# A change to a kernel

A Trainium2 kernel in raw Bass for eight cores. Each change is traced through the code before it is run; then its result is given, and at the end why.

## The inputs

From the reference program:

~~~python
kernel_name = 'mk_xattn_ffn_d2_seqx_r8_b441b2'
~~~

The reference program's inputs, by name, type and shape, before any split over the cores:

~~~text
x: float32 [16, 64, 512]
ctx_4096: float32 [16, 64, 512]
pos_BxS2: int32 [16, 64]
mask_BxSxS2_ik0: int32 [16, 64, 64]
L0_xattn_Wq: float32 [512, 4096]
L0_xattn_Wk: float32 [512, 1024]
L0_xattn_Wv: float32 [512, 1024]
L0_xattn_Wo: float32 [4096, 512]
L0_ffn_w_gate: float32 [256, 512]
L0_ffn_s_wgate: float32 [256]
L0_ffn_w_up: float32 [256, 512]
L0_ffn_s_wup: float32 [256]
L0_ffn_w_down: float32 [512, 256]
L0_ffn_s_wdown: float32 [512]
L0_ffn_inv_gate: float32 [512]
L0_ffn_inv_up: float32 [512]
L0_ffn_inv_inter: float32 [256]
L1_xattn_Wq: float32 [1536, 512]
L1_xattn_Wk: float32 [384, 512]
L1_xattn_Wv: float32 [384, 512]
L1_xattn_Wo: float32 [512, 1536]
L1_ffn_gate: float32 [8, 16]
L1_ffn_kernel: float32 [512, 512]
L1_ffn_bias: float32 [512]
L1_ffn_lora_A: float32 [16, 32, 512]
L1_ffn_lora_B: float32 [16, 512, 32]
L1_ffn_lora_A_shared: float32 [32, 512]
L1_ffn_lora_B_shared: float32 [512, 32]
~~~

## The kernel

This version passes the check below. Parts that the changes do not touch are left out, as marked.

~~~python
from contextlib import ExitStack
import concourse.bass as bass
from concourse import mybir
P = 128
F32 = mybir.dt.float32
F32R = mybir.dt.float32r
BF16 = mybir.dt.bfloat16
I32 = mybir.dt.int32
U32 = mybir.dt.uint32
ALU = mybir.AluOpType
ACT = mybir.ActivationFunctionType
AX = mybir.AxisListType.X
CORES = 8
B, S, E = 16, 64, 512
NB = B // CORES
KE = E // P
MAX_POS = 512
EPS = 1e-5
QMAX = 127.0
ROUND = 12582912.0
LIMIT = 10.0
INTER = 256
NLORA, RANK = 16, 32
HIDDEN = -1e18
D0, G0 = 128, 8
D1, G1 = 96, 4
HPG = 4
SCALE0, SCALE1 = float(D0) ** -0.5, float(D1) ** -0.5
THIRDS = 3
OUT_PARTS = 2
WARM_FIRST, WARM_X = 14, 5
WARM_STEP = 4
GROUPS = G0 + G1
RAW_SLOTS, RING_SLOTS = 9, 3
UNITS_SPLIT = (0, 1, 2, 3, 4, 5)
CHUNKS = [("K0", P, KE, E)]
OUT_LAG = 3
SIDE = ["V0", "K1", "V1"] + [f"o{_g}" for _g in range(G0)]
# ... lines 39 to 45 left out
NAMES = [c[0] for c in CHUNKS]
SHAPE = {c[0]: c[1:] for c in CHUNKS}
WHOLE = ["K0", "V0", "q0", "q1", "K1", "q2", "V1"] + [_n for _g in range(OUT_LAG, G0) for _n in (f"q{_g}", f"o{_g - OUT_LAG}") if _n not in [f"o{_u}" for _u in UNITS_SPLIT]]
WHOLE += [f"o{_u}" for _u in range(G0 - OUT_LAG, G0) if _u not in UNITS_SPLIT] + [f"r{_g}" for _g in range(G1)] + [f"p{_g}" for _g in range(G1)] + ["KN"]
KEPT = ["KX", "VX"]
RAWS = [n for n in NAMES if n not in KEPT]
SPLIT = [f"o{_u}" for _u in UNITS_SPLIT] + ["GU", "DN"]
FOLDED = ["A", "B"]
PARTS = [(n, h) for n in SPLIT for h in range(2)]
KEYS_QUERIES = ["K0", "q0", "q1", "K1"] + [f"q{g}" for g in range(2, G0)]
PROJ = [n for n in WHOLE if n[0] in "KVq" and n != "KN"] + ["KX", "VX", "KL", "r0", "VL", "r1", "r2", "r3"]
TURNS = ["KX", "inter", "x2", "KL", "r0", "r1", "r2", "r3", "x3"]
ROTATED = KEYS_QUERIES
STAGED = KEYS_QUERIES + ["KX", "KL", "r0", "r1", "r2", "r3"]
ROW_PARTS = [("inv_gate", E), ("inv_up", E), ("inv_inter", INTER), ("s_gate_up", 2 * INTER), ("s_down", E), ("bias", E)]
def row_at(part):
    at = 0
    for name, n in ROW_PARTS:
        if name == part:
            return at, n
        at += n
def need(eng, sem, value):
    if value > 0:
        eng.wait_ge(sem, value)
def build(nc, x, ctxT, pos, mask, table, rows, gcol, eye32, las, lbs, w, out):
    with ExitStack() as ctx:
        def sb(name, shape, dt=F32):
            return ctx.enter_context(nc.sbuf_tensor(name, shape, dt))
        def sem(name):
            return ctx.enter_context(nc.semaphore(name))
        def bank(name, n=1):
            return ctx.enter_context(nc.psum_tensor(name, [P, n, 512], F32))
# ... lines 78 to 82 left out
        x_f = sb("x_f", [P, KE, P])
        xres = sb("xres", [P, E])
        xn = sb("xn", [P, E])
# ... lines 86 to 91 left out
        sines = sb("sines", [P, 2, 512])
# ... lines 93 to 97 left out
        at_l = sb("at_l", [P, 2, HPG, P], F32R)
        pT = sb("pT", [P, 512])
        iq_int = sb("iq_int", [P, INTER], F32R)
        at = sb("at", [P, 2, HPG, P])
        q_int = sb("q_int", [P, 2, KE, P], F32R)
        ae = sb("ae", [P, KE, 2 * RANK])
        be = sb("be", [2 * RANK, E])
        ax = sb("ax", [2 * RANK, P])
        gates = sb("gates", [P, NLORA * RANK // P])
        eyes = sb("eyes", [P, RANK])
        row = {n: sb(f"row_{n}", [P, k]) for n, k in ROW_PARTS}
        stats = sb("stats", [P, 2, 6])
        mv = sb("mv", [P, 2])
        veps = sb("veps", [P, 1])
        rstd = sb("rstd", [P, 1])
# ... lines 113 to 120 left out
        amax = sb("amax", [P, 3])
        qscale = sb("qscale", [P, 3])
        rscale = sb("rscale", [P, 3])
# ... lines 124 to 126 left out
        ps_p = bank("ps_p")[:, 0, :]
        ps_a = bank("ps_a", 2)
        ps_y = bank("ps_y")[:, 0, :]
        raw_loaded = [[sem(f"raw_loaded{i}_{h}") for h in range(2)] for i in range(RAW_SLOTS)]
        k0_loaded = [sem(f"k0_loaded{k}") for k in range(KE)]
        kept_loaded = [[sem(f"kept_loaded{i}_{h}") for h in range(2)] for i in range(len(KEPT))]
        s = {n: sem(n) for n in [
            "ctx_loaded", "x_loaded", "pos_loaded", "mask_loaded", "rope_loaded", "lora_loaded", "stored",
            "raw_used", "down_used", "w_scaled", "w_hi", "w_lo",
            "ident_zero", "ident_ready", "mhalf_set", "pos_step", "mask_ready", "rope_turned", "rope_ready", "x0_turned", "x_copied",
            "x_copied_act", "proj_ready", "proj_taken0", "proj_taken1", "rotated", "x_half", "turn_ready", "turn_taken",
            "scores", "scores_taken", "rowmax", "negmax", "exps", "rinv", "probs", "probsT", "pT_taken",
            "attn", "at_lo", "ring_used", "at_taken", "at_taken_dve", "x_added", "ln_stats", "ln_aggr", "ln_veps", "ln_rstd", "x_normed",
            "weighted", "folded", "fold_mm", "fold_taken", "ax", "ax_copied", "x_biased", "y_final", "out_ready"]}
        f = {n: sem(f"ffn_{n}") for n in [
            "xb", "xs_gate", "xs_up", "amax", "scale", "rscale", "q_gate", "q_up", "qT_gate", "qT_up",
            "qT_gate_ok", "qT_up_ok", "gate_mm", "up_mm", "residual", "gate", "gate_s", "up", "sigmoid", "inter", "clipped", "xs_inter", "iq", "down"]}
        r_loaded = {n: sem(f"{n}_loaded") for n, _ in ROW_PARTS}
        taken = [s["proj_taken0"], s["proj_taken1"]]
        gate_xs, up_xs = sm[:, 0, :], sm[:, 1, :]
        xb = xn[:, 0:E // 2].bitcast(BF16)
        g_out, u_out = sines[:, 0, 0:INTER], sines[:, 0, INTER:2 * INTER]
        e_out, i_out = sines[:, 1, 0:INTER], sines[:, 1, INTER:2 * INTER]
        gs_out = xn[:, E // 2:E]
        inter_b = mask_add[:, 0:INTER // 2].bitcast(BF16)
        iqT_int = iq_int[:, :].rearrange("p (k n) -> p k n", k=INTER // P)
        k0T = kT[:, :].rearrange("p (g n) -> p g n", g=G0)
        k1T = kT[:, :].rearrange("p (g c n) -> p g c n", g=G1, c=2)
        def v1(t):
            return t[:, 0:NB * G1 * D1].rearrange("p (b n) -> p b n", b=NB)
        def raw_view(name):
            rows_, blocks, cols = SHAPE[name]
            at = kept[:, KEPT.index(name), :] if name in KEPT else raw[:, RAWS.index(name) % RAW_SLOTS, :]
            return at[0:rows_, 0:blocks * cols].rearrange("p (k n) -> p k n", k=blocks)
        def parts(name):
            rows_, blocks, cols = SHAPE[name]
            both = (t[0:rows_, SPLIT.index(name) % RING_SLOTS, 0:blocks * cols] for t in (ring_h, ring_l))
            return tuple(t.rearrange("p (k n) -> p k n", k=blocks) for t in both)
        def half(view, h):
            n = (view.shape[1] + 1) // 2
            return view[:, 0:n, :] if h == 0 else view[:, n:, :]
        def halves_done(name, h):
            return 2 * SPLIT.index(name) + h + 1
        def split_done(eng, name):
            eng.wait_ge(s["w_lo"], halves_done(name, 1))
        def proj(name, cols=512):
            return ps_proj[:, PROJ.index(name) % 2, 0:cols]
        def proj_free(eng, name):
            n = PROJ.index(name)
            need(eng, taken[n % 2], n // 2)
        def proj_ready(name):
            if name in WHOLE:
                return s["raw_used"], WHOLE.index(name) + 1
            return s["proj_ready"], ["KX", "VX", "KL", "VL"].index(name) + 1
        def proj_out(name):
            n = PROJ.index(name)
            return taken[n % 2], n // 2 + 1
        def staged_at(name):
            return staged[:, STAGED.index(name) % 2, :]
        def staged_free(eng, name):
            n = STAGED.index(name)
            if n >= 2:
                last = STAGED[n - 2]
                if last in ROTATED:
                    eng.wait_ge(s["rotated"], ROTATED.index(last) + 1)
                else:
                    eng.wait_ge(s["turn_ready"], TURNS.index(last) + 1)
        def scores_bank(u):
            return proj(f"r{G1 - 2}") if u == GROUPS - 1 else ps_s
        def x_halves():
            return [t[:, 0:E // 2].rearrange("p (k n) -> p k n", k=KE // 2) for t in (ps_t, ps_a[:, 1, :])]
        def gate_halves():
            return [t[:, 0:E // 2].rearrange("p (k n) -> p k n", k=KE // 2) for t in (ps_p, ps_s)]
        def out_parts(other=ps_y):
            n = E // OUT_PARTS
            return [(ps[:, 0:n], slice(n * i, n * i + n)) for i, ps in enumerate([ps_s, other])]
        def factor_A():
            return ps_t[:, 0:KE * RANK].rearrange("p (k n) -> p k n", k=KE)
# ... lines 205 to 220 left out
        def loaded(name, h):
            if name in KEPT:
                return kept_loaded[KEPT.index(name)][h], 16
            n = RAWS.index(name)
            return raw_loaded[n % RAW_SLOTS][h], 16 * (n // RAW_SLOTS + (n % RAW_SLOTS != 0))
        @block.sync
        def _(sp):
            sp.dma_start(pos_raw[:, :], pos).then_inc(s["pos_loaded"], 16)
            sp.dma_start(ctx_f[:, :, :], ctxT).then_inc(s["ctx_loaded"], 16)
            for k in range(KE):
                sp.dma_start(raw_view("K0")[:, k, :], w["K0"][:, k, :]).then_inc(k0_loaded[k], 16)
            sp.dma_start(xres[:, :], x).then_inc(s["x_loaded"], 16)
            for h in range(2):
                sp.dma_start(mask_raw[64 * h:64 * h + 64, :], mask).then_inc(s["mask_loaded"], 16)
            for name in NAMES[1:]:
                load_weight(sp, name)
                for part in {"GU": ["s_down"], "VX": ["inv_gate", "inv_up", "inv_inter", "s_gate_up"], "p3": ["bias"]}.get(name, []):
                    at, n = row_at(part)
                    sp.dma_start(row[part][:, :], rows[at:at + n].partition_broadcast(P)).then_inc(r_loaded[part], 16)
                if name == "B":
                    for dst, src in [(gates[:, :], gcol), (eyes[:, :], eye32), (be[RANK:2 * RANK, :], lbs),
                                     (ae[:, :, RANK:2 * RANK], las.rearrange("p (k n) -> p k n", k=KE))]:
                        sp.dma_start(dst, src).then_inc(s["lora_loaded"], 16)
            for n, (_, cc) in enumerate(out_parts()):
                sp.wait_ge(s["out_ready"], n + 1)
                sp.dma_start(out[:, cc], xres[:, cc]).then_inc(s["stored"], 16)
            sp.wait_ge(s["stored"], 16 * OUT_PARTS)
        def pe_whole(pe, job, name, src, which=(0, 1)):
            w_ = raw_view(name)
            n = SHAPE[name][2]
            for h in which:
                if h == 0:
                    proj_free(pe, job)
                pe.wait_ge(*loaded(name, h))
                for k in (2 * h, 2 * h + 1):
                    last = pe.matmul(proj(job, n), src[:, k, :], w_[:, k, :], start=k == 0, stop=k == KE - 1)
            if 1 in which:
                last.then_inc(s["raw_used"] if job in WHOLE else s["proj_ready"], 1)
        def pe_heads(pe, name, src, heads=range(HPG)):
            w_ = raw_view(name)
            for i in heads:
                for k in range(KE):
                    if i == 0 and k == 0:
                        proj_free(pe, name)
                    if i == 0 and name == "K0":
                        pe.wait_ge(k0_loaded[k], 16)
                    elif i == 0 and k % (KE // 2) == 0:
                        pe.wait_ge(*loaded(name, k // (KE // 2)))
                    last = pe.matmul(proj(name)[:, i * P:i * P + P], w_[:, k, i * P:i * P + P], src[:, k, :],
                                     start=k == 0, stop=k == KE - 1)
            if HPG - 1 in heads:
                last.then_inc(s["raw_used"], 1)
        def pe_turn(pe, name, pieces):
            n = TURNS.index(name)
            need(pe, s["turn_taken"], n)
            pe.wait_ge(s["ident_ready"], 1)
            for i, src in enumerate(pieces):
                last = pe.transpose(ps_t[0:src.shape[1], i * P:i * P + P], src, ident[:, :])
            last.then_inc(s["turn_ready"], 1)
        def pe_turn_staged(pe, name, dim):
            pe.wait_ge(*proj_out(name))
            pe_turn(pe, name, [staged_at(name)[:, i * dim:i * dim + dim] for i in range(4)])
        def pe_turn_x(pe, name, n):
            if name != "x0":
                need(pe, s["turn_taken"], TURNS.index(name))
            pe.wait_ge(s["ident_ready"], 1)
            for h, ps in enumerate(x_halves()):
                pe.wait_ge(s["x_normed"], 2 * (n - 1) + h + 1)
                for i in range(KE // 2):
                    k = KE // 2 * h + i
                    last = pe.transpose(ps[:, i, :], xn[:, k * P:k * P + P], ident[:, :])
                last.then_inc(s["x0_turned"] if name == "x0" else s["turn_ready"] if h else s["x_half"], 1)
        def x_copied(eng, n, h):
            if n == 1:
                eng.wait_ge(s["x_copied_act"], h + 1)
            else:
                eng.wait_ge(*((s["x_copied_act"], n + 1) if h else (s["x_copied"], n - 1)))
        def pe_scores(pe, u):
            if u < G0:
# ... lines 300 to 315 left out
        def pe_probsT(pe, u):
            pe.wait_ge(s["probs"], u + 1)
            need(pe, s["pT_taken"], u)
            for i in range(2 if u < G0 else 4):
                last = pe.transpose(ps_p[:, i * P:i * P + P], sm[:, u % 2, i * P:i * P + P], ident[:, :])
            last.then_inc(s["probsT"], 1)
# ... lines 322 to 337 left out
        def out_weights(u):
            return f"o{u}" if u < G0 else f"p{u - G0}"
        def pe_output(pe, u, blocks=range(HPG)):
            name = out_weights(u)
            n = SHAPE[name][1]
            pe.wait_ge(s["at_taken"], u + 1)
            need(pe, s["at_taken_dve"], u - G0 + 1)
            if u in UNITS_SPLIT:
                wh, wl = parts(name)
                for k in blocks:
                    pe.wait_ge(s["w_lo"], halves_done(name, k // 2))
                    pe.matmul(ps_y, at_h[:, u % 2, k, :], wh[:, k, :], start=False, stop=False)
                    pe.matmul(ps_y, at_h[:, u % 2, k, :], wl[:, k, :], start=False, stop=False)
                pe.wait_ge(s["at_lo"], UNITS_SPLIT.index(u) + 1)
                for k in blocks:
                    last = pe.matmul(ps_y, at_l[:, u % 2, k, :], wh[:, k, :], start=False, stop=u == G0 - 1 and k == n - 1)
                if n - 1 in blocks:
                    last.then_inc(s["ring_used"], 1)
                return
            for k in blocks:
                if k >= n:
                    continue
                if k % 2 == 0:
                    pe.wait_ge(*loaded(name, k // 2))
                last = pe.matmul(ps_y, at[:, u % 2, k, :], raw_view(name)[:, k, :], start=False, stop=u in (G0 - 1, GROUPS - 1) and k == n - 1)
            if n - 1 in blocks:
                last.then_inc(s["raw_used"], 1)
        def pe_side(pe, i, h):
            if i < OUT_LAG:
                pe_whole(pe, SIDE[i], SIDE[i], ctx_f, (h,))
            else:
                pe_output(pe, i - OUT_LAG, (2 * h, 2 * h + 1))
        def pe_fold(pe, name):
            n = FOLDED.index(name)
            if n == 0:
                pe.wait_ge(s["lora_loaded"], 64)
                pe.wait_ge(s["turn_taken"], TURNS.index("r3") + 1)
            need(pe, s["fold_taken"], n)
            pe.wait_ge(s["folded"], n + 1)
            if n:
                last = pe.matmul(ps_t[0:RANK, :], eyes[:, :], raw_view(name)[:, 0, :], start=True, stop=True)
            else:
                for k in range(KE):
                    last = pe.matmul(ps_t[:, k * RANK:k * RANK + RANK], raw_view(name)[:, 0, k * P:k * P + P], eyes[:, :], start=True, stop=True)
            last.then_inc(s["fold_mm"], 1)
        def pe_gate_up(pe, m, high, low):
            cc = slice(INTER * m, INTER * m + INTER)
            for k in range(KE):
                if m == 0 and k % (KE // 2) == 0:
                    pe.wait_ge(f["qT_gate_ok"], k // (KE // 2) + 1)
                pe.matmul(ps_a[:, m, 0:INTER], q_int[:, m, k, :], high[:, k, cc], start=k == 0, stop=False)
                last = pe.matmul(ps_a[:, m, 0:INTER], q_int[:, m, k, :], low[:, k, cc], start=False, stop=k == KE - 1)
            return last
        def pe_warm(pe, n, ps=ps_p):
            for _ in range(n):
                pe.matmul(ps[:, 0:P], ident[:, :], ident[:, :], start=True, stop=True)
        def pe_warm_after(pe, ps, *steps):
            for step, value in steps:
                pe.wait_ge(step, value)
                pe_warm(pe, WARM_STEP, ps)
        def pe_residual(pe):
            pe.matmul(ps_y, ident[:, :], xres[:, :], start=True, stop=False)
        @block.tensor
        def _(pe):
# ... lines 402 to 447 left out
            for h, ps in enumerate(gate_halves()):
                pe.wait_ge(f["q_gate"], h + 1)
                for i in range(KE // 2):
                    k = KE // 2 * h + i
                    last = pe.transpose(ps[:, i, :], gate_xs[:, k * P:k * P + P], ident[:, :])
                last.then_inc(f["qT_gate"], 1)
            pe.wait_ge(f["q_up"], 1)
            for k in range(KE):
                last = pe.transpose(ps_t[:, k * P:k * P + P], up_xs[:, k * P:k * P + P], ident[:, :])
            last.then_inc(f["qT_up"], 1)
            pe_gate_up(pe, 0, gu_h, gu_l).then_inc(f["gate_mm"], 1)
            pe.wait_ge(f["qT_up_ok"], 1)
            pe_gate_up(pe, 1, gu_h, gu_l).then_inc(f["up_mm"], 1)
            pe_whole(pe, "VX", "VX", ctx_f)
            pe.wait_ge(f["iq"], 1)
            pe_turn(pe, "inter", [gate_xs[:, k * P:k * P + P] for k in range(INTER // P)])
            dn_h, dn_l = parts("DN")
            split_done(pe, "DN")
            pe.wait_ge(s["turn_taken"], TURNS.index("inter") + 1)
            for n, (dst, cc) in enumerate(out_parts(ps_p)):
                for k in range(INTER // P):
                    pe.matmul(dst, iqT_int[:, k, :], dn_h[:, k, cc], start=k == 0, stop=False)
                    last = pe.matmul(dst, iqT_int[:, k, :], dn_l[:, k, cc], start=False, stop=k == INTER // P - 1)
                last.then_inc(f["down"], 1)
            pe.wait_ge(s["x_added"], 2)
            pe_residual(pe)
            pe_turn_x(pe, "x2", 2)
            for name, w_name in (("KL", "KX"), ("r0", "r0")):
                for h in range(2):
                    x_copied(pe, 2, h)
                    pe_whole(pe, name, w_name, x_f, (h,))
# ... lines 479 to 507 left out
            pe_output(pe, G0 + 2, (0, 1))
            pe_attend(pe, G0 + 3)
            pe_output(pe, G0 + 2, (2,))
            pe_fold(pe, "B")
            pe_output(pe, G0 + 3)
            pe.wait_ge(s["fold_taken"], 2)
            pe_turn_x(pe, "x3", 3)
            halves = out_parts()
            def adapt(k):
                return pe.matmul(ps_p[0:2 * RANK, 0:P], ae[:, k, :], x_f[:, k, :], start=k == 0, stop=k == KE - 1)
            def kernel(n, ks):
                dst, cc = halves[n]
                for k in ks:
                    if n == 0 and k % (KE // 2) == 0:
                        pe.wait_ge(*loaded("KN", k // (KE // 2)))
                    pe.matmul(dst, x_f[:, k, :], raw_view("KN")[:, k, cc], start=k == 0, stop=False)
            def lora_out(n):
                dst, cc = halves[n]
                pe.matmul(dst, ax[:, :], be[:, cc], start=False, stop=True).then_inc(s["y_final"], 1)
            x_copied(pe, 3, 0)
            adapt(0)
# ... lines 529 to 539 left out
        def act_hi(act, name, h):
            if name == "DN":
                act.wait_ge(s["w_scaled"], h + 1)
            else:
                act.wait_ge(*loaded(name, h))
            need(act, s["ring_used"], SPLIT.index(name) - RING_SLOTS + 1)
            act.activation(half(parts(name)[0], h), half(raw_view(name), h), ACT.Copy).then_inc(s["w_hi"], 1)
        def act_x_copy(act):
            for h, ps in enumerate(x_halves()):
                act.wait_ge(s["x0_turned"], h + 1)
                act.activation(x_f[:, KE // 2 * h:KE // 2 * h + KE // 2, :], ps, ACT.Copy).then_inc(s["x_copied_act"], 1)
        def act_x(act, name):
            act.wait_ge(s["turn_ready"], TURNS.index(name) + 1)
            act.activation(x_f[:, KE // 2:KE, :], x_halves()[1], ACT.Copy).then_inc(s["x_copied_act"], 1)
        def act_v0(act, i):
            act.wait_ge(*proj_ready(f"V{i}"))
            act.activation(v[:, 512 * i:512 * i + 512], proj(f"V{i}"), ACT.Copy).then_inc(taken[PROJ.index(f"V{i}") % 2], 1)
        def act_qT(act, u):
            name, dim = f"r{u - G0}", D1
            act.wait_ge(s["turn_ready"], TURNS.index(name) + 1)
            need(act, s["scores"], u - 1)
            act.activation(qT[0:dim, u % 2, :].rearrange("p (b h q) -> p h b q", b=NB, h=HPG),
                           ps_t[0:dim, :].rearrange("p (h b q) -> p h b q", b=NB, h=HPG), ACT.Copy).then_inc(s["turn_taken"], 1)
        def act_exp(act, u, which=range(4)):
            need(act, s["rinv"], u - 1)
# ... lines 565 to 572 left out
        def act_pT(act, u):
            n = 256 if u < G0 else 512
            act.wait_ge(s["probsT"], u + 1)
            need(act, s["attn"], u)
            act.activation(pT[:, 0:n], ps_p[:, 0:n], ACT.Copy).then_inc(s["pT_taken"], 1)
# ... lines 578 to 587 left out
        def attn_free(eng, u):
            if u - 2 in UNITS_SPLIT:
                eng.wait_ge(s["ring_used"], UNITS_SPLIT.index(u - 2) + 1)
            elif u >= 2:
                eng.wait_ge(s["raw_used"], WHOLE.index(out_weights(u - 2)) + 1)
        def act_attn(act, u):
            act.wait_ge(s["attn"], u + 1)
            attn_free(act, u)
            for dst, src in attn_ends(u, 0):
                last = act.activation(dst, src, ACT.Copy)
            last.then_inc(s["at_taken"], 1)
        def act_k1T(act, name, src):
            act.wait_ge(s["turn_ready"], TURNS.index(name) + 1)
            act.wait_ge(s["scores"], G0)
            act.activation(k1T[0:D1, :, src, :], ps_t[0:D1, :].rearrange("p (g n) -> p g n", g=G1), ACT.Copy)\
               .then_inc(s["turn_taken"], 1)
        def v1_ends(job, src, tile):
            return [(v1(tile)[S * src:S * src + S, b, :], proj(job, G1 * D1)[S * b:S * b + S, :], rstd[S * b:S * b + S, :])
                    for b in range(NB)]
        def act_v1(act, job, src):
            act.wait_ge(*proj_ready(job))
            act.wait_ge(s["attn"], G0)
            if job == "VL":
                act.wait_ge(s["ln_rstd"], 3)
            for dst, ps, scale in v1_ends(job, src, v):
                last = act.activation(dst, ps, ACT.Copy, scale=scale if job == "VL" else 1.0)
            last.then_inc(taken[PROJ.index(job) % 2], 1)
        def act_keys(act, name):
            act.wait_ge(*proj_ready(name))
            staged_free(act, name)
            if name == "KL":
                act.wait_ge(s["ln_rstd"], 3)
            act.activation(staged_at(name)[:, 0:G1 * D1], proj(name, G1 * D1), ACT.Copy, scale=rstd[:, :] if name == "KL" else 1.0)\
               .then_inc(taken[PROJ.index(name) % 2], 1)
        @block.scalar
        def _(act):
# ... lines 624 to 641 left out
                act_hi(act, "GU", h)
            act_pT(act, G0 - 1)
            act_attn(act, G0 - 1)
            for h in range(2):
                act_hi(act, "DN", h)
            act.activation(eager[:, :], mhalf[:, :], ACT.Sigmoid)
            act_keys(act, "KX")
            act_k1T(act, "KX", 0)
            act.wait_ge(f["xb"], 2)
            act.activation(xres[:, :], ps_y, ACT.Copy).then_inc(f["residual"], 1)
            act.wait_ge(f["rscale"], 1)
            act.activation(up_xs, up_xs, ACT.Copy, scale=rscale[:, 1:2], bias=ROUND).then_inc(f["q_up"], 1)
            for h, ps in enumerate(gate_halves()):
                act.wait_ge(f["qT_gate"], h + 1)
                act.activation(q_int[:, 0, KE // 2 * h:KE // 2 * h + KE // 2, :], ps, ACT.Copy, bias=-ROUND).then_inc(f["qT_gate_ok"], 1)
            act.wait_ge(f["gate"], 1)
            act.activation(e_out, g_out, ACT.Sigmoid).then_inc(f["sigmoid"], 1)
            act.activation(eager[:, :], mhalf[:, :], ACT.Exp)
            act.wait_ge(s["turn_ready"], TURNS.index("inter") + 1)
            act.activation(iqT_int, ps_t[:, 0:INTER].rearrange("p (k n) -> p k n", k=INTER // P), ACT.Copy, bias=-ROUND)\
               .then_inc(s["turn_taken"], 1)
            act_v1(act, "VX", 0)
            act_x(act, "x2")
            act_keys(act, "KL")
            act_k1T(act, "KL", 1)
            act_qT(act, G0)
            act_v1(act, "VL", 1)
            act_exp(act, G0)
            act_qT(act, G0 + 1)
# ... lines 671 to 682 left out
            act.wait_ge(s["fold_mm"], 1)
            act.activation(ae[:, :, 0:RANK], factor_A(), ACT.Copy).then_inc(s["fold_taken"], 1)
            act_pT(act, G0 + 3)
            act_attn(act, G0 + 3)
            act.wait_ge(s["fold_mm"], 2)
            act.activation(be[0:RANK, :], ps_t[0:RANK, :], ACT.Copy).then_inc(s["fold_taken"], 1)
            act_x(act, "x3")
            act.wait_ge(s["ax"], 1)
            act.activation(ax[:, :], ps_p[0:2 * RANK, 0:P], ACT.Copy).then_inc(s["ax_copied"], 1)
        def sub_lo(eng, dst, src, hi):
            return eng.tensor_tensor(dst, src, hi.bitcast(F32), ALU.subtract)
        def half_lo(eng, name, h):
            eng.wait_ge(s["w_hi"], halves_done(name, h))
            ph, pl = parts(name)
            return sub_lo(eng, half(pl, h), half(raw_view(name), h), half(ph, h))
        def dve_lo(dve, name, *which):
            for h in which:
                half_lo(dve, name, h).then_inc(s["w_lo"], 1)
        def dve_norm(dve, n, beside=()):
            src = ps_y if n in (2, 4) else xres
            if n == 3:
                dve.wait_ge(s["ln_stats"], 4)
                dve.bn_aggr(mv[:, :], stats[:, :, :]).then_inc(s["ln_aggr"], 1)
            else:
                dve.bn_stats(stats[:, 0, :], src[:, :]).then_inc(s["ln_stats"], 1)
                dve.wait_ge(s["ln_stats"], {1: 1, 2: 2, 4: 5}[n])
                dve.bn_aggr(mv[:, :], stats[:, 0, :]).then_inc(s["ln_aggr"], 1)
            dve.wait_ge(s["ln_aggr"], n)
            halves = [slice(E // 2 * h, E // 2 * h + E // 2) for h in range(2)]
            if n >= 3:
                for cc in halves:
                    dve.tensor_scalar(xn[:, cc], src[:, cc], mv[:, 0:1], None, ALU.subtract).then_inc(s["x_normed"], 1)
            dve.tensor_scalar(veps[:, :], mv[:, 1:2], EPS, None, ALU.add).then_inc(s["ln_veps"], 1)
            for work in beside:
                work()
            if n >= 3:
                return
            dve.wait_ge(s["ln_rstd"], n)
            for cc in halves:
                dst = xb if n == 2 else xn
                dve.tensor_scalar(dst[:, cc], src[:, cc], mv[:, 0:1], rstd[:, :], ALU.subtract, ALU.mult)\
                   .then_inc(f["xb"] if n == 2 else s["x_normed"], 1)
        def dve_x_copy(dve, name, n):
            dve.wait_ge(s["x_half"], n)
            dve.tensor_copy(x_f[:, 0:KE // 2, :], x_halves()[0]).then_inc(s["x_copied"], 1)
            dve.wait_ge(s["x_copied_act"], 2 + n)
            dve.wait_ge(s["x_copied"], n)
            dve.engine_nop().then_inc(s["turn_taken"], 1)
        def heads(ap):
            return ap.rearrange("p (h n) -> p h n", h=HPG)
        def dve_rope(dve, name):
            n = STAGED.index(name)
            half_d = D0 // 2
            if name == "K0":
                dve.wait_ge(s["rope_ready"], 1)
            dve.wait_ge(*proj_ready(name))
            staged_free(dve, name)
            dve.tensor_tensor(heads(staged_at(name)), heads(proj(name)), ropeT[:, 0, :].unsqueeze(1).to_broadcast([P, HPG, P]), ALU.mult)
            for i in range(2):
                to, of = slice(half_d * i, half_d * i + half_d), slice(half_d - half_d * i, D0 - half_d * i)
                last = dve.tensor_tensor(heads(sines[to, n % 2, :]), heads(proj(name)[of, :]),
                                         ropeT[to, 1, :].unsqueeze(1).to_broadcast([half_d, HPG, P]), ALU.mult)
            last.then_inc(taken[PROJ.index(name) % 2], 1)
        def dve_mask(dve):
            dve.wait_ge(s["mask_loaded"], 32)
            dve.tensor_scalar(mask_add[:, :], mask_raw[:, :], 0.0, HIDDEN, ALU.is_equal, ALU.mult).then_inc(s["mask_ready"], 1)
            dve.wait_ge(s["mask_ready"], 1)
# ... lines 750 to 764 left out
        def dve_rinv(dve, u):
            dve.wait_ge(s["exps"], 4 * (u + 1))
            need(dve, s["probs"], u - 1)
            dve.reciprocal(rinv[:, u % 2, :], sums[:, u % 2, :]).then_inc(s["rinv"], 1)
        def dve_rows_lo(dve, u):
            dve.wait_ge(s["at_taken"], u + 1)
            lo, hi = (t[:, u % 2, :, :].rearrange("p h (b q) -> p b h q", b=NB) for t in (at_l, at_h))
            sub_lo(dve, lo, ps_a[:, :, 0:256].rearrange("p b (h q) -> p b h q", h=HPG), hi).then_inc(s["at_lo"], 1)
        def dve_attn(dve, u):
            dve.wait_ge(s["attn"], u + 1)
            attn_free(dve, u)
            for dst, src in attn_ends(u, 1):
                last = dve.tensor_copy(dst, src)
            last.then_inc(s["at_taken_dve"], 1)
        def dve_query(dve, i):
            name = f"r{i}"
            dve.wait_ge(*proj_ready(name))
            dve.wait_ge(s["ln_rstd"], 3)
            staged_free(dve, name)
            dve.tensor_scalar(staged_at(name)[:, 0:HPG * D1], proj(name, HPG * D1), rstd[:, :], None, ALU.mult)\
               .then_inc(taken[PROJ.index(name) % 2], 1)
        def dve_position(dve):
            dve.wait_ge(s["pos_loaded"], 16)
            dve.tensor_copy(pos_f[:, 0:1], pos_raw[:, :]).then_inc(s["pos_step"], 1)
            dve.wait_ge(s["pos_step"], 1)
            dve.tensor_scalar(pos_f[:, 1:2], pos_f[:, 0:1], 0.0, float(MAX_POS), ALU.is_lt, ALU.mult).then_inc(s["pos_step"], 1)
            dve.wait_ge(s["pos_step"], 2)
            dve.tensor_tensor(pos_f[:, 0:1], pos_f[:, 0:1], pos_f[:, 1:2], ALU.add).then_inc(s["pos_step"], 1)
            dve.wait_ge(s["pos_step"], 3)
            dve.tensor_scalar(pos_at[:, :], pos_f[:, 0:1], 0.0, float(MAX_POS - 1), ALU.max, ALU.min).then_inc(s["pos_step"], 1)
        def dve_scales(dve, at, n):
            dve.wait_ge(f["amax"], at.stop)
            dve.tensor_scalar(qscale[:, at], amax[:, at], 1.0 / QMAX, 1e-8, ALU.mult, ALU.max).then_inc(f["scale"], 1)
            dve.wait_ge(f["scale"], n)
            dve.reciprocal(rscale[:, at], qscale[:, at]).then_inc(f["rscale"], 1)
            dve.wait_ge(f["rscale"], n)
        def dve_feed_forward(dve):
            dve.wait_ge(f["xb"], 2)
            dve.wait_ge(r_loaded["inv_gate"], 16)
            dve.tensor_tensor(gate_xs, xb, row["inv_gate"][:, :], ALU.mult).then_inc(f["xs_gate"], 1)
            dve.wait_ge(f["xs_gate"], 1)
            dve.tensor_reduce(amax[:, 0:1], gate_xs, AX, ALU.max, apply_absolute_value=True).then_inc(f["amax"], 1)
            dve.wait_ge(f["xs_up"], 2)
            dve.tensor_reduce(amax[:, 1:2], up_xs, AX, ALU.max, apply_absolute_value=True).then_inc(f["amax"], 1)
            dve_scales(dve, slice(0, 2), 1)
            for h in range(2):
                v = gate_xs[:, E // 2 * h:E // 2 * h + E // 2]
                dve.tensor_scalar(v, v, rscale[:, 0:1], ROUND, ALU.mult, ALU.add).then_inc(f["q_gate"], 1)
            dve.wait_ge(f["qT_up"], 1)
            dve.tensor_scalar(q_int[:, 1, :, :], ps_t.rearrange("p (k n) -> p k n", k=KE), -ROUND, None, ALU.add).then_inc(f["qT_up_ok"], 1)
            dve.wait_ge(f["gate_mm"], 1)
            dve.wait_ge(r_loaded["s_gate_up"], 16)
            dve.scalar_tensor_tensor(g_out, ps_a[:, 0, 0:INTER], qscale[:, 0:1], row["s_gate_up"][:, 0:INTER], ALU.mult, ALU.mult).then_inc(f["gate"], 1)
            dve.wait_ge(f["gate"], 1)
            dve.tensor_tensor(gs_out, g_out, row["s_gate_up"][:, INTER:2 * INTER], ALU.mult).then_inc(f["gate_s"], 1)
            dve.wait_ge(f["up_mm"], 1)
            dve.wait_ge(f["gate_s"], 1)
            dve.scalar_tensor_tensor(u_out, ps_a[:, 1, 0:INTER], qscale[:, 1:2], gs_out, ALU.mult, ALU.mult).then_inc(f["up"], 1)
            dve.wait_ge(f["up"], 1)
            dve.wait_ge(f["sigmoid"], 1)
            dve.tensor_tensor(i_out, u_out, e_out, ALU.mult).then_inc(f["inter"], 1)
            dve.wait_ge(f["inter"], 1)
            dve.tensor_scalar(inter_b, i_out, LIMIT, -LIMIT, ALU.min, ALU.max).then_inc(f["clipped"], 1)
            dve.wait_ge(f["clipped"], 1)
            xi = gate_xs[:, 0:INTER]
            dve.wait_ge(f["qT_gate"], 2)
            dve.wait_ge(r_loaded["inv_inter"], 16)
            dve.tensor_tensor(xi, inter_b, row["inv_inter"][:, :], ALU.mult).then_inc(f["xs_inter"], 1)
            dve.wait_ge(f["xs_inter"], 1)
            dve.tensor_reduce(amax[:, 2:3], xi, AX, ALU.max, apply_absolute_value=True).then_inc(f["amax"], 1)
            dve_scales(dve, slice(2, 3), 2)
            dve.tensor_scalar(xi, xi, rscale[:, 2:3], ROUND, ALU.mult, ALU.add).then_inc(f["iq"], 1)
            dve.wait_ge(f["residual"], 1)
            for n, (src, cc) in enumerate(out_parts(ps_p)):
                dve.wait_ge(f["down"], n + 1)
                dve.scalar_tensor_tensor(xres[:, cc], src, qscale[:, 2:3], xres[:, cc], ALU.mult, ALU.add).then_inc(s["x_added"], 1)
                dve.wait_ge(s["x_added"], n + 1)
                dve.bn_stats(stats[:, n, :], xres[:, cc]).then_inc(s["ln_stats"], 1)
        @block.vector
        def _(dve):
            dve.memset(mhalf[:, :], -0.5).then_inc(s["mhalf_set"], 1)
            dve_position(dve)
            dve.wait_ge(s["x_loaded"], 16)
            dve_norm(dve, 1, [lambda: dve_mask(dve)])
            dve_rope(dve, "K0")
            dve_rope(dve, "q0")
            dve_rope(dve, "q1")
            dve_max(dve, 0)
            dve_rope(dve, "K1")
            dve_rinv(dve, 0)
            for i in range(2, G0):
                dve_max(dve, i - 1)
                dve_rope(dve, f"q{i}")
                dve_rinv(dve, i - 1)
                dve_rows_lo(dve, i - 2)
                dve_lo(dve, f"o{i - 2}", 0)
                if i == G0 - 1:
                    dve_max(dve, i)
                dve_lo(dve, f"o{i - 2}", 1)
            dve_rinv(dve, G0 - 1)
            dve_lo(dve, "GU", 0, 1)
            dve_lo(dve, "DN", 0, 1)
            dve.wait_ge(*((s["ring_used"], G0) if G0 - 1 in UNITS_SPLIT else (s["raw_used"], WHOLE.index("o7") + 1)))
            dve_norm(dve, 2)
            dve_feed_forward(dve)
            dve_norm(dve, 3)
            dve_x_copy(dve, "x2", 1)
            dve_query(dve, 0)
            dve_max(dve, G0)
            dve_query(dve, 1)
            dve_rinv(dve, G0)
            dve_query(dve, 2)
            dve_max(dve, G0 + 1)
            dve_rinv(dve, G0 + 1)
            dve_attn(dve, G0)
            dve_query(dve, 3)
            dve_max(dve, G0 + 2)
            dve_rinv(dve, G0 + 2)
            dve_max(dve, G0 + 3)
            dve_attn(dve, G0 + 1)
            dve_rinv(dve, G0 + 3)
            dve_attn(dve, G0 + 2)
            dve_attn(dve, G0 + 3)
            dve.wait_ge(s["raw_used"], WHOLE.index("p3") + 1)
            dve_norm(dve, 4)
            dve_x_copy(dve, "x3", 2)
            dve.wait_ge(r_loaded["bias"], 16)
            dve.tensor_tensor(xres[:, :], ps_y, row["bias"][:, :], ALU.add).then_inc(s["x_biased"], 1)
            dve.wait_ge(s["x_biased"], 1)
            dve.wait_ge(s["ln_rstd"], 4)
            for n, (src, cc) in enumerate(out_parts()):
                dve.wait_ge(s["y_final"], n + 1)
                dve.scalar_tensor_tensor(xres[:, cc], src, rstd[:, :], xres[:, cc], ALU.mult, ALU.add).then_inc(s["out_ready"], 1)
        def pool_root(pool, n):
            pool.wait_ge(s["ln_veps"], n)
            pool.tensor_tensor(rstd[:, :], veps[:, :], mhalf[:, :], ALU.pow).then_inc(s["ln_rstd"], 1)
# ... lines 901 to 913 left out
        def pool_scale(pool, name, h, scales):
            pool.wait_ge(r_loaded["s_down"], 16)
            pool.wait_ge(*loaded(name, h))
            v = half(raw_view(name), h)
            pool.tensor_tensor(v, v, scales[:, :].unsqueeze(1).to_broadcast([P, v.shape[1], v.shape[2]]), ALU.mult).then_inc(s["w_scaled"], 1)
        def pool_weigh(pool, name, c):
            pool.wait_ge(s["lora_loaded"], 64)
            pool.wait_ge(*loaded(name, c // (KE // 2)))
            t = raw_view(name)[:, c, :]
            pool.tensor_scalar(t, t, gates[:, c:c + 1], None, ALU.mult).then_inc(s["weighted"], 1)
        def pool_sum(pool, name):
            n = FOLDED.index(name)
# ... lines 926 to 931 left out
        def pool_probs(pool, u):
            n = S if u < G0 else P
            pool.wait_ge(s["rinv"], u + 1)
            v = sm[:, u % 2, 0:4 * n].rearrange("p (a n) -> p a n", a=4)
            pool.tensor_tensor(v, v, rinv[:, u % 2, :].unsqueeze(2).to_broadcast([P, 4, n]), ALU.mult).then_inc(s["probs"], 1)
        @block.gpsimd
        def _(pool):
            pool.memset(ident[:, :], 0.0).then_inc(s["ident_zero"], 1)
            pool.wait_ge(s["ident_zero"], 1)
            pool.affine_select(out=ident[:, :], in_=ident[:, :], compare_op=ALU.not_equal, fill=1.0, base=0,
                               pattern=[[-1, P]], channel_multiplier=1).then_inc(s["ident_ready"], 1)
            pool.wait_ge(s["pos_step"], 4)
            pool.indirect_dma_start(out=rope[:, :], out_offset=None, in_=table,
                                    in_offset=bass.IndirectOffsetOnAxis(ap=pos_at[:, :], axis=0)).then_inc(s["rope_loaded"], 16)
            pool.wait_ge(s["mhalf_set"], 1)
            pool_root(pool, 1)
            for name in ("K0", "q0", "q1", "K1"):
                pool_rotate(pool, name)
            pool_probs(pool, 0)
            for i in range(2, G0):
                pool_rotate(pool, f"q{i}")
                pool_probs(pool, i - 1)
            pool_probs(pool, G0 - 1)
            for h in range(2):
                pool_scale(pool, "DN", h, row["s_down"])
            pool_root(pool, 2)
            for h in range(2):
                cc = slice(E // 2 * h, E // 2 * h + E // 2)
                pool.wait_ge(f["xb"], h + 1)
                pool.wait_ge(r_loaded["inv_up"], 16)
                pool.tensor_tensor(up_xs[:, cc], xb[:, cc], row["inv_up"][:, cc], ALU.mult).then_inc(f["xs_up"], 1)
            pool_root(pool, 3)
            for c in range(KE):
                pool_weigh(pool, "A", c)
            pool_sum(pool, "A")
            pool_probs(pool, G0)
            pool_weigh(pool, "B", 0)
            pool_weigh(pool, "B", 1)
            pool_probs(pool, G0 + 1)
            pool_weigh(pool, "B", 2)
            pool_weigh(pool, "B", 3)
            pool_probs(pool, G0 + 2)
            pool_probs(pool, G0 + 3)
            pool_sum(pool, "B")
            pool_root(pool, 4)
def kernel(x, ctx_4096, pos_BxS2, mask_BxSxS2_ik0, L0_xattn_Wq, L0_xattn_Wk, L0_xattn_Wv, L0_xattn_Wo, L0_ffn_w_gate,
# ... lines 978 to 984 left out
    def blocks(m):
        return a(m).reshape(-1, P, a(m).shape[1]).transpose(1, 0, 2)
# ... lines 987 to 1006 left out
    shared = {f"w_{n}": weights[n] for n in NAMES} | {
# ... lines 1008 to 1010 left out
        "eye32": np.tile(np.eye(RANK, dtype=np.float32), (P // RANK, 1)),
# ... lines 1012 to 1016 left out
    for core in range(CORES):
# ... lines 1018 to 1027 left out
    ap = {k: nc.dram_tensor(k, v.shape, mybir.dt.from_np(v.dtype), kind="ExternalInput").ap() for k, v in in_maps[0].items()}
    out = nc.dram_tensor("out", (P, E), F32, kind="ExternalOutput").ap()
# ... lines 1030 to 1034 left out
~~~

## The check

Each version is built for the chip and then run in the instruction-level simulator with its race detector on. The run must end, and the outputs must be finite and agree with the reference within bounds. A version can fail by a data race, a semaphore race, a deadlock, NaN or inf, wrong values, a read of memory that it has not written, or a refusal by the build. The simulator fills memory that was never written with NaN and refuses most reads of bytes that still belong to an earlier tile.

## Change 1, to the kernel above

~~~diff
--- before.py
+++ after.py
@@ -22,6 +22,7 @@
 INTER = 256
 NLORA, RANK = 16, 32
 HIDDEN = -1e18
+LEFT, RIGHT = slice(0, E // 2), slice(E // 2, E)
 D0, G0 = 128, 8
 D1, G1 = 96, 4
 HPG = 4
@@ -101,8 +102,8 @@
         at = sb("at", [P, 2, HPG, P])
         q_int = sb("q_int", [P, 2, KE, P], F32R)
         ae = sb("ae", [P, KE, 2 * RANK])
-        be = sb("be", [2 * RANK, E])
-        ax = sb("ax", [2 * RANK, P])
+        be = sb("be", [P, E])
+        ax = sb("ax", [P, P])
         gates = sb("gates", [P, NLORA * RANK // P])
         eyes = sb("eyes", [P, RANK])
         row = {n: sb(f"row_{n}", [P, k]) for n, k in ROW_PARTS}
@@ -133,13 +134,13 @@
         s = {n: sem(n) for n in [
             "ctx_loaded", "x_loaded", "pos_loaded", "mask_loaded", "rope_loaded", "lora_loaded", "stored",
             "raw_used", "down_used", "w_scaled", "w_hi", "w_lo",
-            "ident_zero", "ident_ready", "mhalf_set", "pos_step", "mask_ready", "rope_turned", "rope_ready", "x0_turned", "x_copied",
+            "ident_zero", "pad_zero", "ident_ready", "mhalf_set", "pos_step", "mask_ready", "rope_turned", "rope_ready", "x0_turned", "x_copied",
             "x_copied_act", "proj_ready", "proj_taken0", "proj_taken1", "rotated", "x_half", "turn_ready", "turn_taken",
             "scores", "scores_taken", "rowmax", "negmax", "exps", "rinv", "probs", "probsT", "pT_taken",
-            "attn", "at_lo", "ring_used", "at_taken", "at_taken_dve", "x_added", "ln_stats", "ln_aggr", "ln_veps", "ln_rstd", "x_normed",
+            "attn", "at_lo", "ring_used", "at_taken", "at_taken_dve", "x_added", "ln_stats", "ln_aggr", "ln_veps", "ln_rstd", "x_normed", "x_centred",
             "weighted", "folded", "fold_mm", "fold_taken", "ax", "ax_copied", "x_biased", "y_final", "out_ready"]}
         f = {n: sem(f"ffn_{n}") for n in [
-            "xb", "xs_gate", "xs_up", "amax", "scale", "rscale", "q_gate", "q_up", "qT_gate", "qT_up",
+            "centred", "xb", "xb_act", "xs_gate", "xs_up", "amax", "scale", "rscale", "q_gate", "q_up", "qT_gate", "qT_up",
             "qT_gate_ok", "qT_up_ok", "gate_mm", "up_mm", "residual", "gate", "gate_s", "up", "sigmoid", "inter", "clipped", "xs_inter", "iq", "down"]}
         r_loaded = {n: sem(f"{n}_loaded") for n, _ in ROW_PARTS}
         taken = [s["proj_taken0"], s["proj_taken1"]]
@@ -148,6 +149,7 @@
         g_out, u_out = sines[:, 0, 0:INTER], sines[:, 0, INTER:2 * INTER]
         e_out, i_out = sines[:, 1, 0:INTER], sines[:, 1, INTER:2 * INTER]
         gs_out = xn[:, E // 2:E]
+        centred = sines[:, 1, :]
         inter_b = mask_add[:, 0:INTER // 2].bitcast(BF16)
         iqT_int = iq_int[:, :].rearrange("p (k n) -> p k n", k=INTER // P)
         k0T = kT[:, :].rearrange("p (g n) -> p g n", g=G0)
@@ -258,13 +260,19 @@
                 last.then_inc(s["raw_used"] if job in WHOLE else s["proj_ready"], 1)
         def pe_heads(pe, name, src, heads=range(HPG)):
             w_ = raw_view(name)
+            if name == "K0":
+                for k in range(KE):
+                    pe.wait_ge(k0_loaded[k], 16)
+                    for i in heads:
+                        last = pe.matmul(proj(name)[:, i * P:i * P + P], w_[:, k, i * P:i * P + P], src[:, k, :],
+                                         start=k == 0 and i == 0, stop=k == KE - 1 and i == HPG - 1)
+                last.then_inc(s["raw_used"], 1)
+                return
             for i in heads:
                 for k in range(KE):
                     if i == 0 and k == 0:
                         proj_free(pe, name)
-                    if i == 0 and name == "K0":
-                        pe.wait_ge(k0_loaded[k], 16)
-                    elif i == 0 and k % (KE // 2) == 0:
+                    if i == 0 and k % (KE // 2) == 0:
                         pe.wait_ge(*loaded(name, k // (KE // 2)))
                     last = pe.matmul(proj(name)[:, i * P:i * P + P], w_[:, k, i * P:i * P + P], src[:, k, :],
                                      start=k == 0, stop=k == KE - 1)
@@ -285,7 +293,10 @@
                 need(pe, s["turn_taken"], TURNS.index(name))
             pe.wait_ge(s["ident_ready"], 1)
             for h, ps in enumerate(x_halves()):
-                pe.wait_ge(s["x_normed"], 2 * (n - 1) + h + 1)
+                if name == "x2" and h:
+                    pe.wait_ge(s["x_centred"], 1)
+                else:
+                    pe.wait_ge(s["x_normed"], {"x0": 1, "x2": 3, "x3": 4}[name] + h)
                 for i in range(KE // 2):
                     k = KE // 2 * h + i
                     last = pe.transpose(ps[:, i, :], xn[:, k * P:k * P + P], ident[:, :])
@@ -459,16 +470,19 @@
             pe.wait_ge(f["qT_up_ok"], 1)
             pe_gate_up(pe, 1, gu_h, gu_l).then_inc(f["up_mm"], 1)
             pe_whole(pe, "VX", "VX", ctx_f)
+            pe_warm(pe, 2)
             pe.wait_ge(f["iq"], 1)
             pe_turn(pe, "inter", [gate_xs[:, k * P:k * P + P] for k in range(INTER // P)])
             dn_h, dn_l = parts("DN")
             split_done(pe, "DN")
+            pe_warm(pe, 2)
             pe.wait_ge(s["turn_taken"], TURNS.index("inter") + 1)
             for n, (dst, cc) in enumerate(out_parts(ps_p)):
                 for k in range(INTER // P):
                     pe.matmul(dst, iqT_int[:, k, :], dn_h[:, k, cc], start=k == 0, stop=False)
                     last = pe.matmul(dst, iqT_int[:, k, :], dn_l[:, k, cc], start=False, stop=k == INTER // P - 1)
                 last.then_inc(f["down"], 1)
+            pe_warm(pe, 4, ps_a[:, 0, :])
             pe.wait_ge(s["x_added"], 2)
             pe_residual(pe)
             pe_turn_x(pe, "x2", 2)
@@ -511,6 +525,8 @@
             pe_fold(pe, "B")
             pe_output(pe, G0 + 3)
             pe.wait_ge(s["fold_taken"], 2)
+            pe.wait_ge(s["pad_zero"], 2)
+            pe.wait_ge(s["lora_loaded"], 64)
             pe_turn_x(pe, "x3", 3)
             halves = out_parts()
             def adapt(k):
@@ -550,7 +566,10 @@
                 act.activation(x_f[:, KE // 2 * h:KE // 2 * h + KE // 2, :], ps, ACT.Copy).then_inc(s["x_copied_act"], 1)
         def act_x(act, name):
             act.wait_ge(s["turn_ready"], TURNS.index(name) + 1)
-            act.activation(x_f[:, KE // 2:KE, :], x_halves()[1], ACT.Copy).then_inc(s["x_copied_act"], 1)
+            act.activation(x_f[:, KE // 2:KE, :], x_halves()[1], ACT.Copy, scale=-1.0 if name == "x2" else 1.0).then_inc(s["x_copied_act"], 1)
+        def act_centre(act):
+            act.wait_ge(s["ln_aggr"], 3)
+            act.activation(xn[:, RIGHT], xres[:, RIGHT], ACT.Identity, bias=mv[:, 0:1], scale=-1.0).then_inc(s["x_centred"], 1)
         def act_v0(act, i):
             act.wait_ge(*proj_ready(f"V{i}"))
             act.activation(v[:, 512 * i:512 * i + 512], proj(f"V{i}"), ACT.Copy).then_inc(taken[PROJ.index(f"V{i}") % 2], 1)
@@ -645,9 +664,11 @@
             for h in range(2):
                 act_hi(act, "DN", h)
             act.activation(eager[:, :], mhalf[:, :], ACT.Sigmoid)
+            act.wait_ge(f["centred"], 1)
+            act.wait_ge(s["ln_rstd"], 2)
+            act.activation(xb[:, RIGHT], centred[:, RIGHT], ACT.Copy, scale=rstd[:, :]).then_inc(f["xb_act"], 1)
             act_keys(act, "KX")
             act_k1T(act, "KX", 0)
-            act.wait_ge(f["xb"], 2)
             act.activation(xres[:, :], ps_y, ACT.Copy).then_inc(f["residual"], 1)
             act.wait_ge(f["rscale"], 1)
             act.activation(up_xs, up_xs, ACT.Copy, scale=rscale[:, 1:2], bias=ROUND).then_inc(f["q_up"], 1)
@@ -661,6 +682,7 @@
             act.activation(iqT_int, ps_t[:, 0:INTER].rearrange("p (k n) -> p k n", k=INTER // P), ACT.Copy, bias=-ROUND)\
                .then_inc(s["turn_taken"], 1)
             act_v1(act, "VX", 0)
+            act_centre(act)
             act_x(act, "x2")
             act_keys(act, "KL")
             act_k1T(act, "KL", 1)
@@ -688,7 +710,7 @@
             act.activation(be[0:RANK, :], ps_t[0:RANK, :], ACT.Copy).then_inc(s["fold_taken"], 1)
             act_x(act, "x3")
             act.wait_ge(s["ax"], 1)
-            act.activation(ax[:, :], ps_p[0:2 * RANK, 0:P], ACT.Copy).then_inc(s["ax_copied"], 1)
+            act.activation(ax[0:2 * RANK, :], ps_p[0:2 * RANK, 0:P], ACT.Copy).then_inc(s["ax_copied"], 1)
         def sub_lo(eng, dst, src, hi):
             return eng.tensor_tensor(dst, src, hi.bitcast(F32), ALU.subtract)
         def half_lo(eng, name, h):
@@ -708,20 +730,22 @@
                 dve.wait_ge(s["ln_stats"], {1: 1, 2: 2, 4: 5}[n])
                 dve.bn_aggr(mv[:, :], stats[:, 0, :]).then_inc(s["ln_aggr"], 1)
             dve.wait_ge(s["ln_aggr"], n)
-            halves = [slice(E // 2 * h, E // 2 * h + E // 2) for h in range(2)]
-            if n >= 3:
-                for cc in halves:
-                    dve.tensor_scalar(xn[:, cc], src[:, cc], mv[:, 0:1], None, ALU.subtract).then_inc(s["x_normed"], 1)
+            for cc in {3: (LEFT,), 4: (LEFT, RIGHT)}.get(n, ()):
+                dve.tensor_scalar(xn[:, cc], src[:, cc], mv[:, 0:1], None, ALU.subtract).then_inc(s["x_normed"], 1)
             dve.tensor_scalar(veps[:, :], mv[:, 1:2], EPS, None, ALU.add).then_inc(s["ln_veps"], 1)
             for work in beside:
                 work()
             if n >= 3:
                 return
+            if n == 2:
+                dve.tensor_scalar(centred, src[:, :], mv[:, 0:1], None, ALU.subtract).then_inc(f["centred"], 1)
+                dve.wait_ge(f["centred"], 1)
+                dve.wait_ge(s["ln_rstd"], 2)
+                dve.tensor_scalar(xb[:, LEFT], centred[:, LEFT], rstd[:, :], None, ALU.mult).then_inc(f["xb"], 1)
+                return
             dve.wait_ge(s["ln_rstd"], n)
-            for cc in halves:
-                dst = xb if n == 2 else xn
-                dve.tensor_scalar(dst[:, cc], src[:, cc], mv[:, 0:1], rstd[:, :], ALU.subtract, ALU.mult)\
-                   .then_inc(f["xb"] if n == 2 else s["x_normed"], 1)
+            for cc in (LEFT, RIGHT):
+                dve.tensor_scalar(xn[:, cc], src[:, cc], mv[:, 0:1], rstd[:, :], ALU.subtract, ALU.mult).then_inc(s["x_normed"], 1)
         def dve_x_copy(dve, name, n):
             dve.wait_ge(s["x_half"], n)
             dve.tensor_copy(x_f[:, 0:KE // 2, :], x_halves()[0]).then_inc(s["x_copied"], 1)
@@ -799,7 +823,8 @@
             dve.reciprocal(rscale[:, at], qscale[:, at]).then_inc(f["rscale"], 1)
             dve.wait_ge(f["rscale"], n)
         def dve_feed_forward(dve):
-            dve.wait_ge(f["xb"], 2)
+            dve.wait_ge(f["xb"], 1)
+            dve.wait_ge(f["xb_act"], 1)
             dve.wait_ge(r_loaded["inv_gate"], 16)
             dve.tensor_tensor(gate_xs, xb, row["inv_gate"][:, :], ALU.mult).then_inc(f["xs_gate"], 1)
             dve.wait_ge(f["xs_gate"], 1)
@@ -844,6 +869,8 @@
         def _(dve):
             dve.memset(mhalf[:, :], -0.5).then_inc(s["mhalf_set"], 1)
             dve_position(dve)
+            for padded in (be, ax):
+                dve.memset(padded[2 * RANK:P, :], 0.0).then_inc(s["pad_zero"], 1)
             dve.wait_ge(s["x_loaded"], 16)
             dve_norm(dve, 1, [lambda: dve_mask(dve)])
             dve_rope(dve, "K0")
@@ -955,9 +982,8 @@
             for h in range(2):
                 pool_scale(pool, "DN", h, row["s_down"])
             pool_root(pool, 2)
-            for h in range(2):
-                cc = slice(E // 2 * h, E // 2 * h + E // 2)
-                pool.wait_ge(f["xb"], h + 1)
+            for cc, done in ((LEFT, f["xb"]), (RIGHT, f["xb_act"])):
+                pool.wait_ge(done, 1)
                 pool.wait_ge(r_loaded["inv_up"], 16)
                 pool.tensor_tensor(up_xs[:, cc], xb[:, cc], row["inv_up"][:, cc], ALU.mult).then_inc(f["xs_up"], 1)
             pool_root(pool, 3)
~~~

### Trace

1. The diff, in order.
- Constants: `LEFT, RIGHT` are column slices 0:256 and 256:512.
- `be` and `ax` grow from 64 to 128 partitions, with unchanged free sizes.
- New semaphores: `pad_zero`, `x_centred`, `centred`, `xb_act`.
- `centred = sines[:, 1, :]`.
- `pe_heads` for K0: k outermost, with one `start` and one `stop` for the bank.
- `pe_turn_x`: new counts, and x2's second half waits on `x_centred`.
- Warm matmuls go to `ps_p` (2 and 2) and to `ps_a[:, 0, :]` (4).
- PE waits on `pad_zero` 2 and `lora_loaded` 64 before x3.
- ACT: `act_x` gets a scale, `act_centre` is new, ACT writes the right half of `xb`, and the wait on `xb` 2 goes. `ax` is written on rows 0:64.
- DVE: norm 2 goes through `centred`, norm 3 writes only LEFT, and two memsets are added.
- Pool and DVE wait on `xb` 1 and `xb_act` 1.

2. Names and space. E = 512 is defined before `LEFT, RIGHT`. A tensor's bytes are reserved on all partitions, so `be` stays at 2048 bytes and `ax` at 512. Semaphores: 18 + 4 + 4 for loads, 58 in `s`, 24 in `f`, 6 for rows, plus 4 new, give 118. That is below the 256 on the core, of which some are reserved.

3. Does K0 lose sums with one `start`? PROJ index of K0 is 0, so the bank is `ps_proj[:, 0]` and `proj_free` needs 0; dropping it loses no wait. At k=0, i=0, `start` clears the bits of the whole 2 KiB bank over the four quadrants that M=128 touches, then writes columns 0:128. At k=0, i=1, `start=False` finds clear bits on 128:256 and overwrites; i=2 and i=3 do likewise. At k=1 and k=2 all bits are set and products add. At k=3, i=3 comes `stop`. The Trainium skill's PSUM page gives this as a working idiom: the flag only on the first matmul in the bank, with disjoint columns. It also says `last_mm` has no effect, so absent stops on columns 0:384 cost nothing on the chip. Every k waits for its `k0_loaded[k]`, and `raw_used` rises once. The call with its heads is left out; with the default heads the count holds.

4. Are the padded rows written before use? `dve.memset(padded[2 * RANK:P, :], 0.0)` covers rows 64:128 of `be` and `ax`, starting at partition 64. `be` rows 0:32 come from ACT (`fold_taken` 2), rows 32:64 by DMA (`lora_loaded` 64), and `ax` rows 0:64 from ACT before `ax_copied`. PE waits on `pad_zero` 2, `fold_taken` 2 and `lora_loaded` 64. The wait on `ax_copied` would be in left-out lines and is unchanged. Rows 64:128 contribute 0 times 0. The DMA and the memset touch disjoint rows.

5. Counts of `x_normed`. Norm 1 gives 2, norm 2 gives 0, norm 3 gives 1 (total 3), norm 4 gives 2 (total 5). PE waits: x0 on 1 and 2; x2 on 3 for h=0; x3 on 4 and 5. Each matches its own write.

6. Is `sines[:, 1, :]` free when DVE writes `centred`? The rope of q7 has STAGED index 9 and uses slot 1; Pool's `pool_rotate` reads it (body left out). DVE first waits on `raw_used` for o7. That output needs attention unit 7, whose scores need the rotated q7, so the read is behind. The later writers are `e_out` (columns 0:256, ACT) and `i_out` (columns 256:512, DVE). DVE's read of LEFT precedes `gate`, on which ACT waits, with `xb` waited on between. ACT's read of RIGHT precedes `xb_act`, on which DVE waits at the head of `dve_feed_forward`. Both overwrites are ordered.

7. Does the removed `act.wait_ge(f["xb"], 2)` open a PSUM collision? ACT reads `ps_y` into `xres`, and DVE reads `ps_y` for statistics and for `centred`. ACT now waits on `f["centred"]` 1, raised by DVE's last read of `ps_y` in norm 2; the rest of norm 2 reads SBUF. The bank is therefore not shared in time. PE's writes ended before DVE's norm.

8. `xb` is bf16 over xn columns 0:256; RIGHT is xn fp32 columns 128:256, LEFT is 0:128, disjoint. The old reader, PE's x0 transposes, is known done to ACT through `x0_turned`. Readers: Pool LEFT after `xb` 1 and RIGHT after `xb_act` 1; DVE waits on both. Norm 3 overwrites xn LEFT after DVE waited on `xs_up` 2, which covers Pool's reads. `rstd` is rewritten by `pool_root(pool, 3)` after `ln_veps` 3, which follows DVE's wait on `xb_act`, so ACT's read of `rstd` is done.

9. Can ACT's earlier block deadlock? ACT now waits on `centred` and `ln_rstd` 2 before `act_keys(act, "KX")`. `centred` needs DVE's norm 2, which needs o7 from PE. PE's order around o7 and the KX turn is left out (402 to 447). If the KX turn stood before o7, PE would wait on `proj_out("KX")` and a cycle would close. ACT takes KX only after `act_attn(act, G0 - 1)`, so o7's input is ready before KX's copy; the printed order gives no cause to place the turn first, but no printed line excludes it. `ln_rstd` 2 needs `pool_scale` of DN, on whose `w_scaled` ACT's `act_hi` already waited. A hidden PE wait on `xb` 2 would also starve; none is printed.

10. Sign of `act_centre`. Identity with scale -1 and bias mean gives mean − x in xn RIGHT. PE transposes it into `x_halves()[1]`; `act_x` for x2 multiplies by -1.0, giving x − mean in x_f blocks 2 and 3. x3 uses scale 1 and DVE-written values. The `[P, 1]` bias is legal for ACTIVATE.

11. Ordering of `act_centre`. It waits on `ln_aggr` 3, behind both `x_added` writes and the last use of `gs_out` in xn RIGHT. `mv` is next written in norm 4, after p3's `raw_used`, which PE reaches after waiting on `x_centred`. The `xres` rewrite lies later still. ACT waits for DVE there, and DVE needs only `iqT_int`, which ACT issued before. No cycle.

12. Warm matmuls. `ps_p` was read by ACT for gate half 0; PE passed `qT_gate_ok` 2 before the new pairs. DVE reads `ps_p` only after `down`, and the pairs come before those matmuls, whose first has `start`. `ps_a[:, 0, :]` was read by DVE for `gate`; PE waited on `iq` 1, which DVE raises later. While those four run, DVE reads `ps_s` and `ps_p`, other banks. The leftover bits on columns 0:128 were already set by gate matmuls. `pe_attend` is left out, but its bit state does not change.

13. Values: norm 2 subtracts, then scales, both in fp32 before the bf16 write, as the fused form did; ACT's rounding can move a value by at most a last place.

14. Weighing. No fault follows from the printed lines. The riskiest new access is ACT's read of `ps_y` without the old wait, closed by `act.wait_ge(f["centred"], 1)`. The remaining doubt is PE's hidden order around o7 and KX, a possible deadlock. The forecast is a pass.

Verdict before the run: it passes the check (chance of passing: 85 in 100).

### Result

The version passed the check.

## Why change 1 passed

A near version failed with a data race:

~~~text
RaceCondition: Serialization hazard (Pool instruction with Q7 core 4 writing SBUF partitions 64-79 then Pool instruction with Q7 core 0 writing SBUF partitions 64-79): the earlier instruction is Pool instruction #5 and engine Pool is only synchronized with Pool instructions through #4 when the current instruction issues; two Q7 cores both reading, or both writing, the same 16 SBUF partitions at the same time can corrupt data and hang the Pool engine (seen on trn2 hardware). Make the Pool engine wait for the earlier instruction's completion before it issues the current one.
Earlier instruction:
[cut]
~~~

From that version to this one (the hunks that bear on the fault; 5 others are left out):

~~~diff
--- before.py
+++ after.py
@@ -266,5 +266,5 @@
                     for i in heads:
                         last = pe.matmul(proj(name)[:, i * P:i * P + P], w_[:, k, i * P:i * P + P], src[:, k, :],
-                                         start=k == 0, stop=k == KE - 1)
+                                         start=k == 0 and i == 0, stop=k == KE - 1 and i == HPG - 1)
                 last.then_inc(s["raw_used"], 1)
                 return
@@ -871,4 +870,6 @@
             dve.memset(mhalf[:, :], -0.5).then_inc(s["mhalf_set"], 1)
             dve_position(dve)
+            for padded in (be, ax):
+                dve.memset(padded[2 * RANK:P, :], 0.0).then_inc(s["pad_zero"], 1)
             dve.wait_ge(s["x_loaded"], 16)
             dve_norm(dve, 1, [lambda: dve_mask(dve)])
@@ -964,6 +965,4 @@
         def _(pool):
             pool.memset(ident[:, :], 0.0).then_inc(s["ident_zero"], 1)
-            for t in (be, ax):
-                pool.memset(t[2 * RANK:P, :], 0.0).then_inc(s["pad_zero"], 1)
             pool.wait_ge(s["ident_zero"], 1)
             pool.affine_select(out=ident[:, :], in_=ident[:, :], compare_op=ALU.not_equal, fill=1.0, base=0,
~~~

The zeroing of rows 64:128 could most easily have broken. The near version did it on Pool, with `pool.memset(t[2 * RANK:P, :], 0.0)` between the memset of `ident` and `pool.wait_ge(s["ident_zero"], 1)`. Q7 cores are counted from the operand's start partition, so core 4 of the `ident` memset (start 0) and core 0 of a pad memset (start 64) both write partitions 64-79. The message names exactly those cores and partitions and says that Pool was synchronized only through #4 when the later instruction issued. The pair is likely the `ident` memset (#5) and the memset of `be`. The rule is in the message; the GPSIMD page agrees that consecutive Pool instructions are no barrier between cores.

Here DVE writes the pads with `dve.memset(padded[2 * RANK:P, :], 0.0)`. PE reads them only after `pe.wait_ge(s["pad_zero"], 2)`.

The near version's K0 loop also had `start=k == 0` for every head. By the PSUM page's `first_mm` rule, each later head's start at k=0 clears the earlier heads' bits. Heads 0 to 2 would then lose their k=0 product at k=1 (not run to that point). `start=k == 0 and i == 0` prevents it.

On a chip. No chip run of this version is shown, and a pass in the simulator leaves that open.

The trace in hindsight. Step 4 closed the padded rows through `pad_zero`, and step 3 closed the K0 flags. The trace did not ask which engine may zero rows 64:128, which is the near version's fault.

Step 11, "DVE needs only `iqT_int`", is false: DVE also waits on `f["residual"]`, which ACT likewise issues earlier, so there is still no cycle.

Step 12, "its bit state does not change", is false: each warm matmul on `ps_a[:, 0, :]` has `start=True`, clears the whole bank's bits and sets only columns 0:128, so 128:256, set by the gate matmuls, end clear.

Steps 3, 4, 6, 9 and 12 leaned on left-out lines. The pass settles step 9's doubt about a deadlock around o7 and KX in the simulator. Step 13's last-place bound was a guess; the pass shows only values within bounds.

To carry over. When a change adds a Pool write that starts at another partition than its neighbours, map the Q7 cores from each start partition and look for a completion wait between them. When a matmul loop is reordered to interleave groups in one bank, recheck which matmul carries `start`.
